# A change to a kernel

A Trainium2 kernel in raw Bass. Each change is traced through the code before it is run; then its result is given, and at the end why.

## The inputs

From the reference program:

~~~python
kernel_name = 'mk_flamingo_gated_d1_seqx_r4_226f30'
~~~

The reference program's inputs, by name, type and shape:

~~~text
x: float32 [4, 512, 256]
ctx_1024: float32 [4, 512, 256]
fside_BxSx3_0: float32 [4, 512, 3]
g_xattn: float32 [1]
g_ffn: float32 [1]
L0_xattn_Wq: float32 [256, 256]
L0_xattn_bq: float32 [256]
L0_xattn_Wk: float32 [256, 256]
L0_xattn_bk: float32 [256]
L0_xattn_Wv: float32 [256, 256]
L0_xattn_bv: float32 [256]
L0_xattn_Wo: float32 [256, 256]
L0_xattn_bo: float32 [256]
L0_xattn_dist_emb: float32 [33, 16]
L0_ffn_gate_w: float32 [16, 256]
L0_ffn_w1: float32 [16, 256, 128]
L0_ffn_w3: float32 [16, 256, 128]
L0_ffn_w2: float32 [16, 128, 256]
~~~

## The kernel

This version passes the check below. Parts that the changes do not touch are left out, as marked.

~~~python
from contextlib import ExitStack
import numpy as np
import concourse.bass as bass
from concourse import mybir
ALU = mybir.AluOpType
ACT = mybir.ActivationFunctionType
F32 = mybir.dt.float32
BF16 = mybir.dt.bfloat16
F16 = mybir.dt.float16
I32 = mybir.dt.int32
AX = mybir.AxisListType
RMAX = bass.bass_isa.ReduceOp.max
P = 128
B, S, D = 4, 512, 256
H, HD = 16, 16
NT = S // P
C = D // P
G = 4
NG = H // G
STEPS = B * NG
BINS = 32
FAR = 1e30
E, TOPK, INTER = 16, 4, 128
PARTS = 3
QPART = [0, 0, 1, 0, 2, 1]
KPART = [0, 1, 0, 2, 0, 1]
NPROD = len(QPART)
ROWS = NPROD * HD
NSLOT = 8
NROWS = ROWS + PARTS * NSLOT
KROWS = NROWS + PARTS
STACK_DMAS = 2 * NPROD + PARTS + 1
EPS = 1e-5
XS, WS = 64.0, 16.0
QSCALE = 1.0 / float(np.sqrt(HD))
NP_RING = 8
NE = G * NT
NM = 8
def step_units():
    order = []
    for i in range(NM // 2):
        order += [("e", 3 * i), ("e", 3 * i + 1), ("m", 2 * i), ("e", 3 * i + 2), ("m", 2 * i + 1)]
    return order + [("t", 0)] + [("e", e) for e in range(3 * NM // 2, NE)]
def extras(s):
    b, g = divmod(s, NG)
    if s == -1:
        return [("xT", 0), ("q", 0), ("k", 0), ("rk", 0), ("nr", 0)]
    out = []
    if g == 0:
        out.append(("v", b))
        if b >= 2:
            out.append(("sc", b - 2))
    if g == 1:
        if b + 1 < B:
            out.append(("xT", b + 1))
        if b >= 1:
            out.append(("wo", b - 1))
    if g == 2:
        if b + 1 < B:
            out.append(("rk", b + 1))
        if b >= 1:
            out.append(("nT", b - 1))
        if b + 1 < B:
            out += [("q", b + 1), ("k", b + 1), ("nr", b + 1)]
    if g == 3 and b >= 1:
        out.append(("lg", b - 1))
    return out
LATE = {0: [("sc", B - 2), ("wo", B - 1)], 2: [("nT", B - 1)], 3: [("lg", B - 1)], 6: [("sc", B - 1)]}
def ring_order():
    order = list(extras(-1)) + [("m", 0)] * NM + [("t", 0)]
    for s in range(STEPS):
        order += extras(s)
        if s + 1 < STEPS:
            order += [("m", s + 1)] * NM + [("t", s + 1)]
    for n in range(B * E):
        order += [("gu", n)] + LATE.get(n, [])
    return order
RING = {what: n for n, what in enumerate(ring_order())}
def bin_thresholds():
    def binned(d2):
        return np.float32(np.sqrt(d2)) / np.float32(5.0) * np.float32(BINS)
    out = np.zeros((1, BINS + 1), np.float32)
    for j in range(1, BINS + 1):
        t = np.float32((5.0 * j / BINS) ** 2)
        while binned(np.nextafter(t, np.float32(0))) >= j:
            t = np.nextafter(t, np.float32(0))
        while binned(t) < j:
            t = np.nextafter(t, np.float32(np.inf))
        out[0, j] = t
    return out
THRESHOLDS = bin_thresholds()
NEAR = float(THRESHOLDS[0, BINS])
def gated_block(nc, x, ctx_t, pos, pos_cols, g_x, g_f, wq, wk, bqk_cols, wv, bv, wo, bo, emb, emb_rows, gate_t,
                w1, w3, w2, nthr, slots, out_t):
    q_dram = nc.dram_tensor("q_parts", (C, PARTS, P, S), BF16, kind="Internal").ap()
    k_dram = nc.dram_tensor("k_parts", (C, PARTS, P, S), BF16, kind="Internal").ap()
    nq_dram = nc.dram_tensor("near_bias", (PARTS, P, S), BF16, kind="Internal").ap()
    nk_dram = nc.dram_tensor("near_keys", (P, S), BF16, kind="Internal").ap()
    sc_dram = nc.dram_tensor("scores", (E, B * S), F32, kind="Internal").ap()
    with ExitStack() as ctx:
        def sb(name, shape, dt=F32):
            return ctx.enter_context(nc.sbuf_tensor(name, shape, dt))
        def sem(name):
            return ctx.enter_context(nc.semaphore(name))
        W = [ctx.enter_context(nc.psum_tensor(f"W{i}", [P, 1024], F32)) for i in range(2)]
        SC = [ctx.enter_context(nc.psum_tensor(f"SC{i}", [P, S], F32)) for i in range(3)]
        O = ctx.enter_context(nc.psum_tensor("O", [P, S], F32))
        Y = [[SC[0], SC[1]], [SC[2], O]]
# ... lines 109 to 116 left out
        wq_sb, wk_sb, wv_sb = (sb(n, [P, C, D]) for n in ("wq_sb", "wk_sb", "wv_sb"))
# ... lines 118 to 129 left out
        before = sb("before", [P, P])
# ... lines 131 to 136 left out
        V = sb("V", [P, NT * H, 2 * HD])
        mneg = sb("mneg", [P, H, NT])
# ... lines 139 to 147 left out
        d2 = sb("d2", [P, 2, NT, S])
# ... lines 149 to 165 left out
        lg = sb("lg", [P, NT, E])
# ... lines 167 to 182 left out
        def w13(e):
            t = w13a[:, :] if e < 8 else w13b
            return t.rearrange("p (e l m i) -> p e l m i", e=8, l=2, m=4)[:, e % 8]
# ... lines 186 to 191 left out
        in_x = [sem(f"in_x{b}") for b in range(B)]
        stack_in = [sem(f"stack_in{c}") for c in range(C)]
        in_ctx, in_pos, in_qkw, in_bqk, in_vow = (sem(n) for n in "in_ctx in_pos in_qkw in_bqk in_vow".split())
# ... lines 195 to 197 left out
        w_full, w_free = sem("w_full"), sem("w_free")
        idents, wo_zero, ones_set, tabs_done, tg_done, npos_done = (
            sem(n) for n in "idents wo_zero ones_set tabs_done tg_done npos_done".split())
        veps_done, rstd_done, xn_done, yn_done, xb_done = (
            sem(n) for n in "veps_done rstd_done xn_done yn_done xb_done".split())
        qk_full, parts_done, v_done = (
            sem(n) for n in "qk_full parts_done v_done".split())
        parts_out = [sem(f"parts_out{i}") for i in range(2)]
        sq_done, d2_sum, d2_done, ext_done, extr_done, step_done = (
            sem(n) for n in "sq_done d2_sum d2_done ext_done extr_done step_done".split())
        m_done, m_split, m_in, qk_done, granted, exp_done, pv_done = (
            sem(n) for n in "m_done m_split m_in qk_done granted exp_done pv_done".split())
        oT_done, lg_done, lgexp_done, score_done, scT_done, sc_out = (
            sem(n) for n in "oT_done lg_done lgexp_done score_done scT_done sc_out".split())
        whi_done, wlo_done, silu_done, t1_done, act_done, w2_used = (
            sem(n) for n in "whi_done wlo_done silu_done t1_done act_done w2_used".split())
        near_tiles = sem("near_tiles")
        osb_done, out_done = sem("osb_done"), sem("out_done")
        nf_done, sel_done, rows_done, rows_out = (sem(n) for n in "nf_done sel_done rows_done rows_out".split())
        sq_neg = sem("sq_neg")
        dve_chain, pool_chain = sem("dve_chain"), sem("pool_chain")
        block = ctx.enter_context(nc.Block())
        EXPS = STEPS * NE
        def row(ap):
            return ap.rearrange("(o n) -> o n", o=1).broadcast_to([P, ap.shape[0]])
        @block.sync
        def _(sp):
            def load_x(b):
                sp.dma_start(x_sb[:, b * NT:(b + 1) * NT, :],
                             x[b].rearrange("(t p) d -> p t d", p=P)).then_inc(in_x[b], 16)
            def load_ctx(b):
                if b:
                    sp.wait_ge(w_full, RING["v", b - 1] + 1)
                sp.dma_start(cT[:, :, :], ctx_t[:, b * S:(b + 1) * S].rearrange("(c p) s -> p c s", p=P)
                             ).then_inc(in_ctx, 16)
            def load_pos(b):
                if b:
                    sp.wait_ge(sq_done, NT * b)
                sp.dma_start(pos_sb[:, :], pos[b:b + 1, :].broadcast_to([P, S * 3])).then_inc(in_pos, 16)
            def store_parts(b):
                if b:
                    sp.wait_ge(stack_in[1], 16 * STACK_DMAS * b)
                for i in range(2 * C):
                    n = 2 * C * b + i
                    sp.wait_ge(parts_done, n + 1)
                    sp.dma_start((k_dram if i >= C else q_dram)[i % C].rearrange("a p s -> p a s"),
                                 parts[:, n % 2, :, :]).then_inc(parts_out[n % 2], 16)
            def store_rows(b):
                sp.wait_ge(rows_done, b + 1)
                sp.dma_start(nk_dram, selT).then_inc(rows_out, 16)
                sp.dma_start(nq_dram.rearrange("a p s -> p a s"), nparts).then_inc(rows_out, 16)
            def load_stacks(b, c):
                for out in parts_out:
                    sp.wait_ge(out, 16 * C * (b + 1))
                if b:
                    sp.wait_ge(qk_done, NE * ((b - 1) * NG + 2 * c + 2))
                for stack, dram, order in ((Qst, q_dram, QPART), (Kst, k_dram, KPART)):
                    for g in range(NPROD):
# ... lines 256 to 268 left out
            def load_max_rows(s):
                g = s % NG
                sp.wait_ge(m_split, s + 1)
                for i in range(PARTS):
                    sp.dma_start(Qst[NROWS + i:NROWS + i + 1, G * g:G * g + G, :].rearrange(
                        "o h (t q) -> o (h t) q", q=P), mpart[:, g, i, :]).then_inc(m_in, 16)
            def store_scores(b):
                sp.wait_ge(scT_done, b + 1)
                sp.dma_start(sc_dram[:, b * S:(b + 1) * S], scT[:, :]).then_inc(sc_out, 16)
            load_x(0)
            load_ctx(0)
            for w, t in ((wq, wq_sb), (wk, wk_sb)):
                sp.dma_start(t[:, :, :], w.rearrange("(c p) n -> p c n", p=P)).then_inc(in_qkw, 16)
            load_pos(0)
            for b in range(1, B):
# ... lines 284 to 288 left out
            for s in range(-1, STEPS):
                b, g = divmod(s, NG)
                if s >= 0 and b + 1 < B:
                    if g == 1:
                        load_ctx(b + 1)
                        if b + 2 < B:
                            load_pos(b + 2)
                    if g == 2:
# ... lines 297 to 304 left out
            def load_expert(e):
                if e >= 2:
                    sp.wait_ge(wlo_done, e - 1)
                r = raw[:, e % 2, :]
                for i, w in enumerate((w1, w3)):
                    sp.dma_start(r[:, i * D:(i + 1) * D].rearrange("p (c i) -> p c i", c=C),
                                 w[e].rearrange("(c p) i -> p c i", p=P)).then_inc(in_raw[e % 2], 16)
                sp.dma_start(r[:, 2 * D:3 * D], w2[e]).then_inc(in_raw[e % 2], 16)
            def load_scores(n):
                b, e = divmod(n, E)
                if n == 0:
                    sp.wait_ge(qk_done, EXPS)
                if e == 0:
                    sp.wait_ge(sc_out, 16 * (b + 1))
                if n >= 3:
                    sp.wait_ge(t1_done, n - 2)
                sp.dma_start(sbc[:, n % 3, :], sc_dram[e:e + 1, b * S:(b + 1) * S].broadcast_to([P, S])
                             ).then_inc(in_scores[n % 3], 16)
            def store_out(b):
                sp.wait_ge(osb_done, b + 1)
                sp.dma_start(out_t[:, b * S:(b + 1) * S].rearrange("(c p) s -> p c s", p=P),
                             osb[:, :, :]).then_inc(out_done, 16)
# ... lines 327 to 341 left out
        def _(pool):
            links = [0]
            def link(ins):
                links[0] += 1
                ins.then_inc(pool_chain, 1)
                pool.wait_ge(pool_chain, links[0])
# ... lines 348 to 362 left out
            def power():
                powers[0] += 1
                pool.wait_ge(veps_done, powers[0])
                pool.tensor_tensor(rstd[:, :], veps[:, :], nhalf[:, :], ALU.pow).then_inc(rstd_done, 1)
            def split(n):
                pool.wait_ge(qk_full, n + 1)
                if n >= 2:
                    pool.wait_ge(parts_out[n % 2], 16 * (n // 2))
                h, m, l = (parts[:, n % 2, k, :] for k in range(PARTS))
                v = qk32[:, n % 2, :]
                link(pool.tensor_scalar(h, v, 1.0, 1.0, ALU.mult, ALU.mult))
                link(pool.tensor_tensor(v, v, h, ALU.subtract))
                link(pool.tensor_scalar(m, v, 1.0, 1.0, ALU.mult, ALU.mult))
                pool.tensor_tensor(l, v, m, ALU.subtract).then_inc(parts_done, 1)
            def distances(b):
                if b >= 2:
                    pool.wait_ge(step_done, (b - 1) * NG)
                for r in range(NT):
                    n = b * NT + r
                    pool.wait_ge(sq_done, n + 1)
                    o = d2[:, b % 2, r, :]
                    link(pool.tensor_tensor(o, sq[:, 0, :], sq[:, 1, :], ALU.add))
                    pool.tensor_tensor(o, sq[:, 2, :], o, ALU.subtract).then_inc(d2_sum, 1)
                    pool.wait_ge(d2_sum, n + 1)
                    own = o[:, r * P:(r + 1) * P]
                    pool.affine_select(out=own, in_=own, compare_op=ALU.not_equal, fill=-FAR, base=0,
                                       pattern=[[-1, P]], channel_multiplier=1).then_inc(d2_done, 1)
            def reduce_extremes(b):
                pool.wait_ge(ext_done, b + 1)
                pool.partition_all_reduce(extr[:, :], ext[:, :], P, RMAX).then_inc(extr_done, 1)
            def residual(b):
                pool.wait_ge(xn_done, b + 1)
                if b == 0:
                    pool.wait_ge(tabs_done, 1)
                xs = x_sb[:, b * NT:(b + 1) * NT, :]
                pool.tensor_tensor(xs, xs, bo_sb[:, None, :].broadcast_to([P, NT, D]), ALU.add).then_inc(xb_done, 1)
            power()
            distances(0)
            reduce_extremes(0)
            residual(0)
            for s in range(STEPS):
                b, g = divmod(s, NG)
                if g == 0 and b + 1 < B:
                    power()
                    distances(b + 1)
                    residual(b + 1)
                if g == 1:
                    if b >= 1:
                        power()
                    if b + 1 < B:
                        reduce_extremes(b + 1)
                if g == 2 and b + 1 < B:
                    for n in range(2 * C * (b + 1), 2 * C * (b + 2)):
                        split(n)
            for n in range(B * E):
                if n == 1:
                    power()
                pool.wait_ge(silu_done, n + 1)
                pool.wait_ge(in_scores[n % 3], 16 * (n // 3 + 1))
                if n >= 2:
                    pool.wait_ge(act_done, n - 1)
                pool.tensor_tensor(t1[:, n % 2, :], sg[:, n % 2, :], sbc[:, n % 3, :], ALU.mult).then_inc(t1_done, 1)
        @block.scalar
        def _(act):
            act.dma_start(npos[:, :, :], pos_cols).then_inc(in_small, 16)
            act.dma_start(bqk[:, :, :], bqk_cols).then_inc(in_bqk, 16)
            act.dma_start(tg[:, 0:1], row(g_x)).then_inc(in_gates, 16)
            act.dma_start(tg[:, 1:2], row(g_f)).then_inc(in_gates, 16)
# ... lines 431 to 448 left out
            def squares(n):
                act.wait_ge(in_pos, 16 * (n // NT + 1))
                if n:
                    act.wait_ge(d2_sum, n)
                v = pos_sb[:, :].rearrange("p (s a) -> p a s", a=3)
                for a in range(3):
                    ins = nc.scalar.activation(sq[:, a, :], v[:, a, :], ACT.Square, bias=npos[:, n, a:a + 1])
                ins.then_inc(sq_neg, 1)
                act.wait_ge(sq_neg, n + 1)
                nc.scalar.mul(sq[:, 2, :], sq[:, 2, :], -1.0).then_inc(sq_done, 1)
            def router_exp(b):
                act.wait_ge(lg_done, b + 1)
                nc.scalar.activation(pe[:, :, 0:E], lg[:, :, :], ACT.Exp, scale=1.0 / (XS * WS)).then_inc(lgexp_done, 1)
# ... lines 462 to 476 left out
            def split_high(e):
                act.wait_ge(in_raw[e % 2], 48 * (e // 2 + 1))
                if e == 0:
                    act.wait_ge(pv_done, STEPS * NT)
                if e == 8:
                    act.wait_ge(step_done, STEPS)
                nc.scalar.activation(w13(e)[:, 0, :, :], raw[:, e % 2, 0:2 * D].rearrange("p (m i) -> p m i", i=P),
                                     ACT.Copy, scale=WS)
                nc.scalar.activation(w2s[:, e, 0, :], raw[:, e % 2, 2 * D:3 * D], ACT.Copy, scale=WS).then_inc(whi_done, 1)
# ... lines 486 to 498 left out
        def _(dve):
            links, w, norms = [0], [0], [0]
            def link(ins):
                links[0] += 1
                ins.then_inc(dve_chain, 1)
                dve.wait_ge(dve_chain, links[0])
            def slot():
                dve.wait_ge(w_full, w[0] + 1)
                return W[w[0] % 2]
            def used(ins):
                w[0] += 1
                ins.then_inc(w_free, 1)
            def norm_stats(b):
                for t in range(NT):
                    ins = dve.bn_stats(st[:, t, :], x_sb[:, b * NT + t, :])
                link(ins)
                for t in range(NT):
                    ins = dve.bn_aggr(mv[:, t, :], st[:, t, :])
                link(ins)
                dve.tensor_scalar(veps[:, :], mv[:, :, 1], EPS, None, ALU.add).then_inc(veps_done, 1)
            def normalise(b, scale, done):
                norms[0] += 1
                dve.wait_ge(rstd_done, norms[0])
                if scale != 1.0:
                    link(dve.tensor_scalar(rstd[:, :], rstd[:, :], scale, None, ALU.mult))
                for t in range(NT):
                    ins = dve.tensor_scalar(xn[:, t, :], x_sb[:, b * NT + t, :], mv[:, t, 0:1], rstd[:, t:t + 1],
                                            ALU.subtract, ALU.mult)
                ins.then_inc(done, 1)
            def extremes(b):
                dve.wait_ge(d2_done, NT * (b + 1))
                if b:
                    dve.wait_ge(extr_done, b)
                for r in range(NT):
                    ins = dve.max(m8[:, r, :], d2[:, b % 2, r, :])
                link(ins)
                dve.tensor_scalar(nf[:, 0:NT], m8[:, :, 0], -NEAR, None, ALU.is_gt).then_inc(nf_done, 1)
                dve.tensor_reduce(ext[:, 0:1], m8[:, :, 0], AX.X, ALU.max)
                link(dve.scalar_tensor_tensor(out=near8[:, :, :], in0=m8[:, :, :], scalar=-NEAR, in1=m8[:, :, :],
                                              op0=ALU.is_gt, op1=ALU.mult))
                dve.tensor_reduce(ext[:, 1:2], near8[:, :, :], AX.XY, ALU.min, negate=True).then_inc(ext_done, 1)
            many = {}
            def choose_slots(b, t):
                link(dve.tensor_scalar(few[:, 0:1], t[:, NT:NT + 1], NSLOT + 0.5, None, ALU.is_lt))
                link(dve.tensor_scalar(few[:, 1:2], few[:, 0:1], 1.0, None, ALU.is_lt))
                dve.tensor_copy(flags[:, b, 0:1], few[:, 1:2])
                link(dve.tensor_scalar(nslot[:, :], nf[:, 0:NT], few[:, 0:1], None, ALU.mult))
                link(dve.scalar_tensor_tensor(out=nslot[:, :], in0=t[:, 0:NT], scalar=1.0, in1=nslot[:, :],
                                              op0=ALU.add, op1=ALU.mult))
                dve.tensor_tensor(sel.rearrange("p (t n) -> p t n", t=NT), nslot[:, :, None].broadcast_to([P, NT, P]),
                                  slot_of[:, None, :].broadcast_to([P, NT, P]), ALU.is_equal).then_inc(sel_done, 1)
            def near_rows(b, t):
# ... lines 551 to 562 left out
                with dve.If(any_ > 0):
# ... lines 564 to 573 left out
                    split_parts(nparts, brow)
                dve.drain().then_inc(rows_done, 1)
            def split_parts(out, v):
                for i in range(PARTS):
                    dve.tensor_copy(out[:, i, :], v)
                    dve.drain()
                    if i + 1 < PARTS:
                        dve.tensor_tensor(v, v, out[:, i, :], ALU.subtract)
                        dve.drain()
            def correct(tile, b, r, h):
                dist = d2[:, b % 2, bass.ds(r, 1), :].rearrange("p a q -> p (a q)")
                with dve.Fori(1, BINS + 1) as j:
                    dve.tensor_scalar(btmp, dist, nthr_sb[:, bass.ds(j, 1)], gtab[:, bass.ds(j * H + h, 1)],
                                      ALU.is_gt, ALU.mult)
                    dve.drain()
                    dve.tensor_tensor(tile, tile, btmp, ALU.add)
                    dve.drain()
            def row_max(s, qt, pair, tile):
                h = G * (s % NG) + 2 * pair
                out = mneg[:, h:h + 2, bass.ds(qt, 1)].rearrange("p h o -> p (h o)")
                return dve.tensor_reduce(out, tile[:, :].rearrange("p (h k) -> p h k", h=2), AX.X, ALU.max, negate=True)
            def exp_tile(s, e, bank):
                b, g = divmod(s, NG)
                dve.wait_ge(qk_done, e + (s * NE + 1))
                dve.sem_inc(near_tiles, 1)
                correct(SC[bank][:, :], b, e // G, e % G + G * g)
                dve.drain().then_inc(granted, 1)
            def max_slot(s, i, k, base):
                b, g = divmod(s, NG)
                dve.wait_ge(w_full, i * 2 + (base + k + 1))
                dve.sem_inc(near_tiles, 1)
                t = W[(base + k) % 2]
                with dve.If(many[b] > 0):
                    for h in range(2):
                        correct(t[:, h * S:(h + 1) * S], b, i, G * g + 2 * k + h)
                row_max(s, i, k, t)
                dve.drain().then_inc(w_free, 1)
            def grant(s):
                with dve.If(many[s // NG] < 1):
                    dve.sem_inc(granted, NE)
            def units(s):
                b, nb = max(s, 0) // NG, min(s + 1, STEPS - 1) // NG
                base = w[0]
                with dve.If(many[b] + many[nb] > 0):
                    with dve.Fori(0, NM // 2) as i:
                        for k in range(2):
                            if s >= 0:
                                with dve.If(many[b] > 0):
                                    for j in ((0, 1), (2,))[k]:
                                        exp_tile(s, i * 3 + j, (s * NE + j) % 3)
                            if s + 1 < STEPS:
                                max_slot(s + 1, i, k, base)
                with dve.Else():
                    for m in range(NM if s + 1 < STEPS else 0):
                        dve.wait_ge(w_full, base + m + 1)
                        row_max(s + 1, m // 2, m % 2, W[(base + m) % 2]).then_inc(w_free, 1)
                if s + 1 < STEPS:
                    w[0] = base + NM
                    dve.drain().then_inc(m_done, 1)
                    max_parts(s + 1)
                if s >= 0:
                    with dve.If(many[b] > 0):
                        for e in range(3 * NM // 2, NE):
                            exp_tile(s, e, (s * NE + e) % 3)
                if 0 <= s < STEPS - 1:
                    grant(s + 1)
                dve.drain().then_inc(step_done, 1)
            def max_parts(s):
                g = s % NG
                t = slot()[0:H, 0:P]
                link(dve.tensor_copy(mpart[:, g, 0, :], t))
                for i in range(1, PARTS):
                    link(dve.tensor_tensor(mtmp[:, :], t if i == 1 else mtmp[:, :], mpart[:, g, i - 1, :], ALU.subtract))
                    if i + 1 < PARTS:
                        link(dve.tensor_copy(mpart[:, g, i, :], mtmp[:, :]))
                dve.tensor_copy(mpart[:, g, PARTS - 1, :], mtmp[:, :]).then_inc(m_split, 1)
                w[0] += 1
                dve.drain().then_inc(w_free, 1)
            def norm_out(s):
                dve.wait_ge(pv_done, NT * (s + 1))
                q3 = rec[:, :].rearrange("p (q d) -> p q d", d=32)
                link(dve.transpose(rec[:, :], O[:, :]))
                link(dve.reciprocal(rs[:, :], q3[:, :, HD]))
                link(dve.tensor_tensor(q3, q3, rs[:, :, None].broadcast_to([P, S // 32, 32]), ALU.mult))
                dve.transpose(oT[:, s % NG, :], rec[:, :]).then_inc(oT_done, 1)
                dve.wait_ge(oT_done, s + 1)
            def router(b):
                def per_token(v):
                    return v[:, :, None].broadcast_to([P, NT, E])
# ... lines 663 to 680 left out
            def extra(kind, b):
# ... lines 682 to 686 left out
                if kind == "rk":
                    choose_slots(b, t)
                    w[0] += 1
                    dve.drain().then_inc(w_free, 1)
                elif kind == "nr":
                    near_rows(b, t)
                    w[0] += 1
                    dve.drain().then_inc(w_free, 1)
                elif kind == "xT":
                    used(dve.tensor_copy(xnT[:, :, :].rearrange("p c s -> p (c s)"), t[:, :]))
                elif kind == "q" or kind == "k":
                    i = "qk".index(kind)
                    for c in range(C):
                        n = 2 * C * b + C * i + c
                        if n >= 2:
                            dve.wait_ge(parts_done, n - 1)
                        ins = dve.tensor_scalar(qk32[:, n % 2, :], t[:, c * S:(c + 1) * S], bqk[:, i, c:c + 1],
                                                (QSCALE, 1.0)[i], ALU.add, ALU.mult).then_inc(qk_full, 1)
                        if b == 0:
                            if n >= 2:
                                dve.wait_ge(parts_out[n % 2], 16 * (n // 2))
                            dve.drain()
                            split_parts(parts[:, n % 2, :, :], qk32[:, n % 2, :])
                            dve.drain().then_inc(parts_done, 1)
                    w[0] += 1
                    dve.drain().then_inc(w_free, 1)
                elif kind == "v":
                    dve.wait_ge(pv_done, NT * NG * b) if b else dve.wait_ge(ones_set, 1)
                    used(dve.tensor_tensor(V[:, :, 0:HD].rearrange("p (t h) d -> p t h d", t=NT),
                                           t[:, :].rearrange("p (t h d) -> p t h d", t=NT, h=H),
# ... lines 717 to 753 left out
            dve.tensor_tensor(grow[:, 1:], erow[:, 0:BINS], erow[:, 1:BINS + 1], ALU.subtract)
            dve.tensor_scalar(bo_sb[:, :], bo_sb[:, :], tg[:, 0:1], None, ALU.mult).then_inc(tabs_done, 1)
            normalise(0, 1.0, xn_done)
            for h in range(H):
# ... lines 758 to 763 left out
            dve.scalar_tensor_tensor(out=gate_h[:, 1, :, :], in0=gate_sb[:, :, :], scalar=WS, in1=gate_h[:, 0, :, :],
                                     op0=ALU.mult, op1=ALU.subtract).then_inc(tabs_done, 1)
            dve.wait_ge(in_bqk, 16)
            for kind, b in extras(-1):
                if kind == "rk":
                    extremes(0)
                extra(kind, b)
            grant(0)
            units(-1)
            dve.wait_ge(in_vow, 16 * 6)
            for s in range(STEPS):
                b, g = divmod(s, NG)
                for kind, eb in extras(s):
                    extra(kind, eb)
                if s >= 1:
                    norm_out(s - 1)
                if b + 1 < B:
                    if g == 0:
                        dve.wait_ge(in_x[b + 1], 16)
                        norm_stats(b + 1)
                    if g == 1:
                        extremes(b + 1)
                units(s)
                if g == 0 and b + 1 < B:
                    normalise(b + 1, 1.0, xn_done)
                if g == 1 and b >= 1:
                    normalise(b - 1, XS, yn_done)
            def split_low(e):
                dve.wait_ge(whi_done, e + 1)
                r = raw[:, e % 2, :]
                dve.scalar_tensor_tensor(out=w13(e)[:, 1, :, :].rearrange("p m i -> p (m i)"), in0=r[:, 0:2 * D], scalar=WS,
                                         in1=w13(e)[:, 0, :, :].rearrange("p m i -> p (m i)"), op0=ALU.mult, op1=ALU.subtract)
                dve.scalar_tensor_tensor(out=w2s[:, e, 1, :], in0=r[:, 2 * D:3 * D], scalar=WS, in1=w2s[:, e, 0, :],
                                         op0=ALU.mult, op1=ALU.subtract).then_inc(wlo_done, 1)
            def result(b):
                dve.wait_ge(w2_used, E * (b + 1))
                if b:
                    dve.wait_ge(out_done, 16 * b)
                for c in range(C):
                    ins = dve.tensor_scalar(osb[:, c, :], Y[b % 2][c][:, :], 1.0 / WS, None, ALU.mult)
                ins.then_inc(osb_done, 1)
# ... lines 805 to 827 left out
        def _(pe_):
            mm, w, o_n = nc.tensor.matmul, [0], [0]
            def slot():
                if w[0] >= 2:
                    pe_.wait_ge(w_free, w[0] - 1)
                return W[w[0] % 2]
            def full(ins):
                w[0] += 1
                ins.then_inc(w_full, 1)
            def transposes(t):
                for c in range(C):
                    for k in range(NT):
                        ins = nc.tensor.transpose(t[:, c * S + k * P:c * S + (k + 1) * P], xn[:, k, c * P:(c + 1) * P],
                                                  ident[:, :])
                full(ins)
            def extra(kind, b):
                if kind == "xT":
                    pe_.wait_ge(xn_done, b + 1)
                elif kind == "q":
                    pe_.wait_ge(w_free, RING["xT", b] + 1)
                    if b == 0:
                        pe_.wait_ge(in_qkw, 32)
                elif kind == "k":
                    pe_.wait_ge(in_ctx, 16 * (b + 1))
                elif kind == "v" and b == 0:
                    pe_.wait_ge(in_vow, 16 * 6)
                elif kind == "wo":
                    pe_.wait_ge(oT_done, NG * (b + 1))
                elif kind == "nT":
                    pe_.wait_ge(yn_done, b + 1)
                elif kind == "lg":
                    pe_.wait_ge(w_free, RING["nT", b] + 1)
                    pe_.wait_ge(tabs_done, 2)
                elif kind == "sc":
                    pe_.wait_ge(score_done, b + 1)
                elif kind == "rk":
                    pe_.wait_ge(nf_done, b + 1)
                elif kind == "nr":
                    pe_.wait_ge(sel_done, b + 1)
# ... lines 867 to 912 left out
            def exp_scores(s, e):
                b, g = divmod(s, NG)
                n, r, h = s * NE + e, e // G, G * g + e % G
                if e == 0:
                    pe_.wait_ge(m_in, 16 * PARTS * (s + 1))
                if n >= 3:
                    pe_.wait_ge(exp_done, n - 2)
                mm(SC[n % 3][:, :], Kst[0:KROWS, h, r * P:(r + 1) * P], Qst[0:KROWS, h, :], start=True, stop=False,
                   skip_group_check=True)
                for i in range(2):
                    ins = mm(SC[n % 3][:, r * P:(r + 1) * P], ident_h[:, :], diag[:, i, h, :], start=False,
                             stop=(i == 1), skip_group_check=True)
                ins.then_inc(qk_done, 1)
            def max_scores(s, m):
                b, g = divmod(s, NG)
                r = m // 2
                if m == 0 and g % 2 == 0:
                    pe_.wait_ge(stack_in[g // 2], 16 * STACK_DMAS * (b + 1))
                t = slot()
                for i in range(2):
                    h = G * g + 2 * (m % 2) + i
                    mm(t[:, i * S:(i + 1) * S], Qst[0:NROWS, h, r * P:(r + 1) * P], Kst[0:NROWS, h, :],
                       start=True, stop=False, skip_group_check=True)
                    ins = mm(t[:, i * S + r * P:i * S + (r + 1) * P], ident_h[:, :], diag[:, 0, h, :],
                             start=False, stop=True, skip_group_check=True)
                full(ins)
            def max_transpose(s):
                pe_.wait_ge(m_done, s + 1)
                g = s % NG
                full(nc.tensor.transpose(slot()[0:H, 0:P], mneg[:, G * g:G * g + G, :].rearrange("p h t -> p (h t)"),
                                         ident[:, :]))
            def values(s, r):
                b, g = divmod(s, NG)
                if r == 0:
                    if s:
                        pe_.wait_ge(oT_done, s)
                    if g == 0:
                        pe_.wait_ge(w_free, RING["v", b] + 1)
                pe_.wait_ge(exp_done, s * NE + (r + 1) * G)
                for j in range(G):
                    n = s * NE + r * G + j
                    ins = mm(O[32 * j:32 * j + 32, :], V[:, r * H + G * g + j, :], pr[:, n % NP_RING, :],
                             start=(r == 0), stop=(r == NT - 1), skip_group_check=True)
                ins.then_inc(pv_done, 1)
            pe_.wait_ge(idents, 1)
            for kind, b in extras(-1):
                extra(kind, b)
            pe_.wait_ge(tabs_done, 2)
            pe_.wait_ge(ones_set, 1)
            for s in range(-1, STEPS):
                late = s >= 1
                if s >= 0:
                    for kind, b in extras(s):
                        extra(kind, b)
                        if late:
                            values(s - 1, NT - 1)
                            late = False
                for kind, i in step_units():
                    if kind == "e" and s >= 0:
                        exp_scores(s, i)
                        if i == 1 and late:
                            values(s - 1, NT - 1)
                        if i % G == 1 and i > G:
                            values(s, i // G - 1)
                    if kind == "m" and s + 1 < STEPS:
                        max_scores(s + 1, i)
                    if kind == "t" and s + 1 < STEPS:
                        max_transpose(s + 1)
            def gate_up(n):
                b, e = divmod(n, E)
                if b == 0:
                    pe_.wait_ge(wlo_done, e + 1)
                if e == 0:
                    pe_.wait_ge(w_free, RING["nT", b] + 1)
                t = slot()
                for m in range(2):
                    pairs = [(c, i, j) for c in range(C) for i, j in ((0, 0), (0, 1), (1, 0))]
                    for k, (c, i, j) in enumerate(pairs):
                        ins = mm(t[:, m * S:(m + 1) * S], w13(e)[:, i, C * m + c, :], x2T[:, j, c, b * S:(b + 1) * S],
                                 start=(k == 0), stop=(k == len(pairs) - 1))
                full(ins)
# ... lines 994 to 1022 left out
def kernel(**inputs):
# ... lines 1024 to 1027 left out
    given = {
# ... lines 1029 to 1031 left out
        "pos_cols": pos_.reshape(B * NT, P, 3).transpose(1, 0, 2),
        "g_x": a["g_xattn"], "g_f": a["g_ffn"],
        "wq": a["L0_xattn_Wq"], "wk": a["L0_xattn_Wk"],
        "bqk_cols": np.stack([a["L0_xattn_bq"].reshape(C, P), a["L0_xattn_bk"].reshape(C, P)]).transpose(2, 0, 1),
        "wv": a["L0_xattn_Wv"], "bv": a["L0_xattn_bv"], "wo": a["L0_xattn_Wo"], "bo": a["L0_xattn_bo"],
        "emb": a["L0_xattn_dist_emb"], "emb_rows": np.tile(a["L0_xattn_dist_emb"].T, (NSLOT, 1)), "gate_t": a["L0_ffn_gate_w"].T,
        "w1": a["L0_ffn_w1"], "w3": a["L0_ffn_w3"], "w2": a["L0_ffn_w2"], "nthr": -THRESHOLDS,
# ... lines 1039 to 1042 left out
    for name, v in given.items():
        v = np.ascontiguousarray(v)
        arrays[f"in_{name}"] = v
        args[name] = nc.dram_tensor(f"in_{name}", v.shape, mybir.dt.from_np(v.dtype), kind="ExternalInput").ap()
    args["out_t"] = nc.dram_tensor("out_t", (D, B * S), F32, kind="ExternalOutput").ap()
# ... lines 1048 to 1051 left out
~~~

## The check

Each version is built for the chip and then run in the instruction-level simulator with its race detector on. The run must end, and the outputs must be finite and agree with the reference within bounds. A version can fail by a data race, a semaphore race, a deadlock, NaN or inf, wrong values, a read of memory that it has not written, or a refusal by the build. The simulator fills memory that was never written with NaN and refuses most reads of bytes that still belong to an earlier tile.

## Change 1, to the kernel above

~~~diff
--- before.py
+++ after.py
@@ -36,42 +36,29 @@
 NP_RING = 8
 NE = G * NT
 NM = 8
-def step_units():
+def step_units(s):
     order = []
     for i in range(NM // 2):
-        order += [("e", 3 * i), ("e", 3 * i + 1), ("m", 2 * i), ("e", 3 * i + 2), ("m", 2 * i + 1)]
-    return order + [("t", 0)] + [("e", e) for e in range(3 * NM // 2, NE)]
-def extras(s):
+        order += [("x", i), ("m", 2 * i), ("e", 2 * i), ("m", 2 * i + 1), ("e", 2 * i + 1)]
+    order += [("t", 0), ("x", NM // 2)] + [("e", e) for e in range(NM, NE)]
+    drop = "e" if s < 0 else "m t" if s == STEPS - 1 else ""
+    return [u for u in order if u[0] not in drop.split()]
+def extras(s, place):
     b, g = divmod(s, NG)
     if s == -1:
-        return [("xT", 0), ("q", 0), ("k", 0), ("rk", 0), ("nr", 0)]
-    out = []
-    if g == 0:
-        out.append(("v", b))
-        if b >= 2:
-            out.append(("sc", b - 2))
-    if g == 1:
-        if b + 1 < B:
-            out.append(("xT", b + 1))
-        if b >= 1:
-            out.append(("wo", b - 1))
-    if g == 2:
-        if b + 1 < B:
-            out.append(("rk", b + 1))
-        if b >= 1:
-            out.append(("nT", b - 1))
-        if b + 1 < B:
-            out += [("q", b + 1), ("k", b + 1), ("nr", b + 1)]
-    if g == 3 and b >= 1:
-        out.append(("lg", b - 1))
-    return out
+        return {0: [("k", 0), ("xT", 0), ("q", 0), ("rk", 0), ("nr", 0)]}.get(place, [])
+    prev, nxt = b >= 1, b + 1 < B
+    return [(kind, c) for where, at, kind, c, there in (
+        (0, 0, "v", b, True), (0, 1, "sc", b - 2, b >= 2), (0, 2, "wo", b - 1, prev),
+        (1, 0, "k", b + 1, nxt), (1, 2, "xT", b + 1, nxt), (1, 3, "rk", b + 1, nxt), (1, 4, "nr", b + 1, nxt),
+        (2, 0, "q", b + 1, nxt), (2, 1, "nT", b - 1, prev), (3, 1, "lg", b - 1, prev),
+    ) if (where, at) == (g, place) and there]
 LATE = {0: [("sc", B - 2), ("wo", B - 1)], 2: [("nT", B - 1)], 3: [("lg", B - 1)], 6: [("sc", B - 1)]}
 def ring_order():
-    order = list(extras(-1)) + [("m", 0)] * NM + [("t", 0)]
-    for s in range(STEPS):
-        order += extras(s)
-        if s + 1 < STEPS:
-            order += [("m", s + 1)] * NM + [("t", s + 1)]
+    order = []
+    for s in range(-1, STEPS):
+        for kind, i in step_units(s):
+            order += extras(s, i) if kind == "x" else [(kind, s + 1)] if kind in "mt" else []
     for n in range(B * E):
         order += [("gu", n)] + LATE.get(n, [])
     return order
@@ -240,7 +227,7 @@
                 for i in range(2 * C):
                     n = 2 * C * b + i
                     sp.wait_ge(parts_done, n + 1)
-                    sp.dma_start((k_dram if i >= C else q_dram)[i % C].rearrange("a p s -> p a s"),
+                    sp.dma_start((q_dram if i >= C else k_dram)[i % C].rearrange("a p s -> p a s"),
                                  parts[:, n % 2, :, :]).then_inc(parts_out[n % 2], 16)
             def store_rows(b):
                 sp.wait_ge(rows_done, b + 1)
@@ -275,9 +262,9 @@
             def store_scores(b):
                 sp.wait_ge(scT_done, b + 1)
                 sp.dma_start(sc_dram[:, b * S:(b + 1) * S], scT[:, :]).then_inc(sc_out, 16)
+            load_ctx(0)
             load_x(0)
-            load_ctx(0)
-            for w, t in ((wq, wq_sb), (wk, wk_sb)):
+            for w, t in ((wk, wk_sb), (wq, wq_sb)):
                 sp.dma_start(t[:, :, :], w.rearrange("(c p) n -> p c n", p=P)).then_inc(in_qkw, 16)
             load_pos(0)
             for b in range(1, B):
@@ -289,8 +276,9 @@
             for s in range(-1, STEPS):
                 b, g = divmod(s, NG)
                 if s >= 0 and b + 1 < B:
+                    if g == 0:
+                        load_ctx(b + 1)
                     if g == 1:
-                        load_ctx(b + 1)
                         if b + 2 < B:
                             load_pos(b + 2)
                     if g == 2:
@@ -406,14 +394,13 @@
                     power()
                     distances(b + 1)
                     residual(b + 1)
-                if g == 1:
-                    if b >= 1:
-                        power()
-                    if b + 1 < B:
+                if g == 0 and b >= 1:
+                    power()
+                if g in (1, 2) and b + 1 < B:
+                    for n in range(2 * C * (b + 1) + C * (g - 1), 2 * C * (b + 1) + C * g):
+                        split(n)
+                    if g == 1:
                         reduce_extremes(b + 1)
-                if g == 2 and b + 1 < B:
-                    for n in range(2 * C * (b + 1), 2 * C * (b + 2)):
-                        split(n)
             for n in range(B * E):
                 if n == 1:
                     power()
@@ -581,7 +568,7 @@
                         dve.tensor_tensor(v, v, out[:, i, :], ALU.subtract)
                         dve.drain()
             def correct(tile, b, r, h):
-                dist = d2[:, b % 2, bass.ds(r, 1), :].rearrange("p a q -> p (a q)")
+                dist = d2[:, b % 2, r, :]
                 with dve.Fori(1, BINS + 1) as j:
                     dve.tensor_scalar(btmp, dist, nthr_sb[:, bass.ds(j, 1)], gtab[:, bass.ds(j * H + h, 1)],
                                       ALU.is_gt, ALU.mult)
@@ -590,54 +577,73 @@
                     dve.drain()
             def row_max(s, qt, pair, tile):
                 h = G * (s % NG) + 2 * pair
-                out = mneg[:, h:h + 2, bass.ds(qt, 1)].rearrange("p h o -> p (h o)")
-                return dve.tensor_reduce(out, tile[:, :].rearrange("p (h k) -> p h k", h=2), AX.X, ALU.max, negate=True)
-            def exp_tile(s, e, bank):
+                return dve.tensor_reduce(mneg[:, h:h + 2, qt], tile[:, :].rearrange("p (h k) -> p h k", h=2), AX.X, ALU.max, negate=True)
+            def exp_tile(s, e):
                 b, g = divmod(s, NG)
-                dve.wait_ge(qk_done, e + (s * NE + 1))
-                dve.sem_inc(near_tiles, 1)
-                correct(SC[bank][:, :], b, e // G, e % G + G * g)
+                n = s * NE + e
+                dve.wait_ge(qk_done, n + 1)
+                correct(SC[n % 3][:, :], b, e // G, e % G + G * g)
                 dve.drain().then_inc(granted, 1)
-            def max_slot(s, i, k, base):
+            def max_slot(s, m, near):
                 b, g = divmod(s, NG)
-                dve.wait_ge(w_full, i * 2 + (base + k + 1))
-                dve.sem_inc(near_tiles, 1)
-                t = W[(base + k) % 2]
-                with dve.If(many[b] > 0):
-                    for h in range(2):
-                        correct(t[:, h * S:(h + 1) * S], b, i, G * g + 2 * k + h)
-                row_max(s, i, k, t)
-                dve.drain().then_inc(w_free, 1)
+                t = slot()
+                if near:
+                    with dve.If(many[b] > 0):
+                        for h in range(2):
+                            correct(t[:, h * S:(h + 1) * S], b, m // 2, G * g + 2 * (m % 2) + h)
+                used(row_max(s, m // 2, m % 2, t))
             def grant(s):
                 with dve.If(many[s // NG] < 1):
                     dve.sem_inc(granted, NE)
+            def tiles(s, near):
+                for kind, i in step_units(s):
+                    if kind == "x" and 0 < i < NM // 2:
+                        for what, b in extras(s, i):
+                            extra(what, b)
+                        between(s, i)
+                    if kind == "m":
+                        max_slot(s + 1, i, near)
+                    if kind == "e" and near and i < NM:
+                        with dve.If(many[s // NG] > 0):
+                            exp_tile(s, i)
             def units(s):
                 b, nb = max(s, 0) // NG, min(s + 1, STEPS - 1) // NG
-                base = w[0]
+                before_ = w[0], links[0], norms[0]
                 with dve.If(many[b] + many[nb] > 0):
-                    with dve.Fori(0, NM // 2) as i:
-                        for k in range(2):
-                            if s >= 0:
-                                with dve.If(many[b] > 0):
-                                    for j in ((0, 1), (2,))[k]:
-                                        exp_tile(s, i * 3 + j, (s * NE + j) % 3)
-                            if s + 1 < STEPS:
-                                max_slot(s + 1, i, k, base)
+                    tiles(s, True)
+                after = w[0], links[0], norms[0]
+                w[0], links[0], norms[0] = before_
                 with dve.Else():
-                    for m in range(NM if s + 1 < STEPS else 0):
-                        dve.wait_ge(w_full, base + m + 1)
-                        row_max(s + 1, m // 2, m % 2, W[(base + m) % 2]).then_inc(w_free, 1)
+                    tiles(s, False)
+                assert after == (w[0], links[0], norms[0])
                 if s + 1 < STEPS:
-                    w[0] = base + NM
                     dve.drain().then_inc(m_done, 1)
                     max_parts(s + 1)
                 if s >= 0:
+                    for what, c in extras(s, NM // 2):
+                        extra(what, c)
                     with dve.If(many[b] > 0):
-                        for e in range(3 * NM // 2, NE):
-                            exp_tile(s, e, (s * NE + e) % 3)
+                        for e in range(NM, NE):
+                            exp_tile(s, e)
                 if 0 <= s < STEPS - 1:
                     grant(s + 1)
                 dve.drain().then_inc(step_done, 1)
+            def between(s, place):
+                b, g = divmod(s, NG)
+                if s < 0:
+                    return
+                if place == 0 and g == 0 and b + 1 < B:
+                    dve.wait_ge(in_x[b + 1], 16)
+                    norm_stats(b + 1)
+                if place == 1:
+                    if g == 0 and b + 1 < B:
+                        normalise(b + 1, 1.0, xn_done)
+                    if s >= 1:
+                        norm_out(s - 1)
+                    if g == 1 and b + 1 < B:
+                        extremes(b + 1)
+                if place == 3 and g == 1 and b >= 1:
+                    normalise(b - 1, XS, yn_done)
             def max_parts(s):
                 g = s % NG
                 t = slot()[0:H, 0:P]
@@ -695,13 +701,13 @@
                 elif kind == "xT":
                     used(dve.tensor_copy(xnT[:, :, :].rearrange("p c s -> p (c s)"), t[:, :]))
                 elif kind == "q" or kind == "k":
-                    i = "qk".index(kind)
+                    i = "kq".index(kind)
                     for c in range(C):
                         n = 2 * C * b + C * i + c
                         if n >= 2:
                             dve.wait_ge(parts_done, n - 1)
                         ins = dve.tensor_scalar(qk32[:, n % 2, :], t[:, c * S:(c + 1) * S], bqk[:, i, c:c + 1],
-                                                (QSCALE, 1.0)[i], ALU.add, ALU.mult).then_inc(qk_full, 1)
+                                                (1.0, QSCALE)[i], ALU.add, ALU.mult).then_inc(qk_full, 1)
                         if b == 0:
                             if n >= 2:
                                 dve.wait_ge(parts_out[n % 2], 16 * (n // 2))
@@ -764,7 +770,9 @@
             dve.scalar_tensor_tensor(out=gate_h[:, 1, :, :], in0=gate_sb[:, :, :], scalar=WS, in1=gate_h[:, 0, :, :],
                                      op0=ALU.mult, op1=ALU.subtract).then_inc(tabs_done, 1)
             dve.wait_ge(in_bqk, 16)
-            for kind, b in extras(-1):
+            for kind, b in extras(-1, 0):
+                if kind == "xT":
+                    dve.wait_ge(xn_done, 1)
                 if kind == "rk":
                     extremes(0)
                 extra(kind, b)
@@ -772,22 +780,10 @@
             units(-1)
             dve.wait_ge(in_vow, 16 * 6)
             for s in range(STEPS):
-                b, g = divmod(s, NG)
-                for kind, eb in extras(s):
-                    extra(kind, eb)
-                if s >= 1:
-                    norm_out(s - 1)
-                if b + 1 < B:
-                    if g == 0:
-                        dve.wait_ge(in_x[b + 1], 16)
-                        norm_stats(b + 1)
-                    if g == 1:
-                        extremes(b + 1)
+                for kind, b in extras(s, 0):
+                    extra(kind, b)
+                between(s, 0)
                 units(s)
-                if g == 0 and b + 1 < B:
-                    normalise(b + 1, 1.0, xn_done)
-                if g == 1 and b >= 1:
-                    normalise(b - 1, XS, yn_done)
             def split_low(e):
                 dve.wait_ge(whi_done, e + 1)
                 r = raw[:, e % 2, :]
@@ -845,10 +841,10 @@
                     pe_.wait_ge(xn_done, b + 1)
                 elif kind == "q":
                     pe_.wait_ge(w_free, RING["xT", b] + 1)
+                elif kind == "k":
+                    pe_.wait_ge(in_ctx, 16 * (b + 1))
                     if b == 0:
                         pe_.wait_ge(in_qkw, 32)
-                elif kind == "k":
-                    pe_.wait_ge(in_ctx, 16 * (b + 1))
                 elif kind == "v" and b == 0:
                     pe_.wait_ge(in_vow, 16 * 6)
                 elif kind == "wo":
@@ -955,28 +951,27 @@
                              start=(r == 0), stop=(r == NT - 1), skip_group_check=True)
                 ins.then_inc(pv_done, 1)
             pe_.wait_ge(idents, 1)
-            for kind, b in extras(-1):
-                extra(kind, b)
-            pe_.wait_ge(tabs_done, 2)
-            pe_.wait_ge(ones_set, 1)
             for s in range(-1, STEPS):
                 late = s >= 1
-                if s >= 0:
-                    for kind, b in extras(s):
-                        extra(kind, b)
-                        if late:
-                            values(s - 1, NT - 1)
-                            late = False
-                for kind, i in step_units():
-                    if kind == "e" and s >= 0:
+                for kind, i in step_units(s):
+                    if kind == "x":
+                        for what, b in extras(s, i):
+                            extra(what, b)
+                            if late:
+                                values(s - 1, NT - 1)
+                                late = False
+                        if s == -1 and i == 0:
+                            pe_.wait_ge(tabs_done, 2)
+                            pe_.wait_ge(ones_set, 1)
+                    if kind == "e":
                         exp_scores(s, i)
                         if i == 1 and late:
                             values(s - 1, NT - 1)
                         if i % G == 1 and i > G:
                             values(s, i // G - 1)
-                    if kind == "m" and s + 1 < STEPS:
+                    if kind == "m":
                         max_scores(s + 1, i)
-                    if kind == "t" and s + 1 < STEPS:
+                    if kind == "t":
                         max_transpose(s + 1)
             def gate_up(n):
                 b, e = divmod(n, E)
@@ -1032,7 +1027,7 @@
         "pos_cols": pos_.reshape(B * NT, P, 3).transpose(1, 0, 2),
         "g_x": a["g_xattn"], "g_f": a["g_ffn"],
         "wq": a["L0_xattn_Wq"], "wk": a["L0_xattn_Wk"],
-        "bqk_cols": np.stack([a["L0_xattn_bq"].reshape(C, P), a["L0_xattn_bk"].reshape(C, P)]).transpose(2, 0, 1),
+        "bqk_cols": np.stack([a["L0_xattn_bk"].reshape(C, P), a["L0_xattn_bq"].reshape(C, P)]).transpose(2, 0, 1),
         "wv": a["L0_xattn_Wv"], "bv": a["L0_xattn_bv"], "wo": a["L0_xattn_Wo"], "bo": a["L0_xattn_bo"],
         "emb": a["L0_xattn_dist_emb"], "emb_rows": np.tile(a["L0_xattn_dist_emb"].T, (NSLOT, 1)), "gate_t": a["L0_ffn_gate_w"].T,
         "w1": a["L0_ffn_w1"], "w3": a["L0_ffn_w3"], "w2": a["L0_ffn_w2"], "nthr": -THRESHOLDS,
~~~

### Trace

1. The hunks, in order.
- `step_units(s)`: units are now `x0 m0 e0 m1 e1 x1 m2 e2 m3 e3 x2 m4 e4 m5 e5 x3 m6 e6 m7 e7 t x4 e8..e15`, with e dropped for s=-1 and m/t dropped for s=15.
- `extras(s, place)` and `ring_order`: the extras are spread over places 0 to 4 of a step; ring W0/W1.
- SP: `store_parts` swaps q and k, `load_ctx` comes first and moves to g==0, wk before wq (`cT`, `in_ctx`, `in_qkw`, `parts_out`).
- Pool: the second `power` moves to g==0, splits go over g 1 and 2, `reduce_extremes` goes after the k splits.
- DVE: `correct`, `row_max`, `exp_tile`, `max_slot` become static; `near_tiles` increments go; `tiles`, `between` added; norms, `norm_out`, `extremes` move inside the step (`O`, `oT`, `xn`, `mv`, `d2`).
- DVE `extra`: q/k index and scale swapped; `bqk_cols` swapped on the host.
- PE: `extra` waits swapped for k/q; the main loop handles "x" units, with `late` and `values`.

2. Ring order. Do DVE and PE take W slots in the same sequence? PE walks x0, m0, m1, x1, ..., m7, t, x4. DVE runs `extras(s, 0)`, then `tiles` with x1..x3 and m0..m7, then `max_parts` for t, then `extras(s, NM // 2)`. `ring_order` walks the same `step_units`. For s=-1, place 0 gives k, xT, q, rk, nr on all sides. For s=15 only lg at place 1 remains. The counts agree, and the If/Else copies reset `w`, `links`, `norms` and assert equality.

3. q/k swap. `i = "kq".index(kind)` gives k the numbers 4b, 4b+1 and q 4b+2, 4b+3. Scale is `(1.0, QSCALE)[i]`, the host bias stack has bk first, and the store sends i<2 to `k_dram`. All four swap together. PE's first k waits `in_ctx` 16 and `in_qkw` 32, which covers both weights.

4. `cT`. `load_ctx(b+1)` at g==0 waits `w_full` ≥ `RING["v", b] + 1`. v(b) sits at (0,0), k(b) was earlier, and k(b+1) at (1,0) waits `in_ctx` 16(b+2). The overwrite is ordered after both readers.

5. Parts. At b+1=1: k uses n=4,5 in step 1; `split(4)` waits `parts_out[0]` ≥ 32, which q part n=2 of batch 0 supplies. q uses n=6,7 in step 2; DVE waits `parts_done` ≥ 5, which split(4) gives. `split(6)` needs the k store, which the SP issues in `store_parts` (its call site is left out). No printed wait makes a cycle: step 1's `m_split` does not depend on that store.

6. Norms. In (b, g=0): stats(b+1) at place 0, `normalise(b+1)` at place 1, wo at place 2 (its DVE part is left out), and `normalise(b-1)` at (1,3). Pool's order is power, distances, residual, power. `residual` waits `xn_done` b+2, given at place 1, before the second `power` is needed. xT(b+1) at (1,2) has been consumed by DVE from W before `xn` is rewritten at (1,3). This one holds.

7. oT. wo(b-1) at (0,2) waits `oT_done` ≥ 4b; `norm_out(4b-1)` runs at place 1 of that step. `values(s, 0)` is at e5 and waits `oT_done` ≥ s, supplied at place 1 of s. No cycle.

8. The PE loop and `late`. The lines are `late = s >= 1`, then under x: `extra(what, b)`, `if late: values(s - 1, NT - 1); late = False`, and under e: `if i == 1 and late: values(s - 1, NT - 1)`. The e line does not clear `late`. In the old loop every extra came before any e unit, so that did no harm. Is there now an extra after e1 in a step with none at place 0?
- s=1 (b0 g1): k at place 0 clears it. s=2: q clears. s=3: place 1 lg needs b≥1, so no extras; values once at e1.
- s=4: v clears. s=5: k. s=6: q clears.
- s=7 (b1 g3): place 0 is empty. At e1, `values(6, 3)` is issued and `late` stays True. At x1, `extras(7, 1)` = `[("lg", 0)]`; after it, `late` is still True, so `values(6, 3)` is issued a second time.
The same happens at s=11, s=14 (nT 2 at place 1, no q for b=3) and s=15.

9. What does the repeat do at s=7? Its four matmuls have `start=False` since r=3, `stop=True`, and write `O[32*j:32*j+32, :]`. Their wait is `exp_done` ≥ 6·16+16=112, already met. The accumulate bits were set by the first pass, so per the Trainium skill's PSUM page a matmul without the clearing flag adds where the bit is set: the last key block of step 6 enters O twice. `pv_done` goes from 28 to 29.

10. Is DVE's read of O ordered with the repeat? `between(7, 1)` calls `norm_out(6)`, whose wait is `pv_done` ≥ `NT * (s + 1)` = 28. The first `values(6, 3)` meets it. Before that DVE handles lg, whose W slot is filled by PE's lg matmuls, issued ahead of the repeat. So neither wait covers the repeat. DVE's next `w_full` wait is m2's, after `norm_out`. In the other direction the repeat waits on no `oT_done`; that wait stands only under `if r == 0`. The router body is left out, but nothing printed there gives a signal from the repeat, whose only increment is `pv_done`.

11. Hence `dve.transpose(rec[:, :], O[:, :])` and the repeated PE writes to the whole of bank O have no order between them. The skill's PSUM page adds that a TensorE write and a VectorE read of the same bank and quadrant together is a collision. If timing separates them, O is either read before the repeat or after it, and in the latter case the sum and denominator both carry the last block twice, giving finite wrong values.

12. Remaining places. The surplus `pv_done` also lets later waits pass one group early (v at b=2 waits 32, `norm_out(7)` waits 32, reached after `values(7, 2)`), which widens the same fault. `pr` slots 4..7 at s=7 are rewritten only after scores e4..e7, which PE issues after the repeat. `mneg[:, h:h + 2, qt]` and `d2[:, b % 2, r, :]` are static forms of the same bytes. `near_tiles` has no printed waiter.

13. Weighing: the unordered O access at s=7 exists on every schedule and comes before any output is compared. The wrong sum and the early `pv_done` passes follow it. The forecast is a data race on PSUM bank O between PE's second `values(6, 3)` and DVE's `norm_out(6)`, with wrong values as the next possibility.

Verdict before the run: it fails with a data race (chance of passing: 3 in 100).

### Result

The version failed with a data race.

~~~text
PsumBankConflict: PSUM bank conflict (core 0): DVE READ(O) and the earlier PE WRITE(O) both use PSUM bank 7, partitions 0-31, and nothing orders them: the earlier instruction is PE instruction #878 and engine DVE is only synchronized with PE instructions through #877.
Prior Instruction I-19929 :  PE Matmult wait:S[exp_done]>=112 out=[dt.float32@O_set:[[512, 32], [1, 512]]] in=[dt.float32@pr_set+2048:[[4096, 128], [1, 512]], dt.float32@V_set+1792:[[2048, 128], [1, 32]]] start_tensor_calc=False stop_tensor_calc=True tile_size=(128, 32) tile_position=(0, 0) 
Current Instruction I-10607 : DVE StreamTranspose wait:S[pv_done]>=28 out=[dt.float32@rec_set:[[512, 128], [1, 512]]] in=[dt.float32@O_set:[[512, 128], [1, 512]]]  update:S[dve_chain]++1
~~~

## Trying a fix

Step 8 found it. `exp_done` ≥ 112, `pr_set+2048` (slot 108 % 8 = 4) and `V_set+1792` ((3·16+8)·32) identify the repeated `values(6, 3)`, PE #878. DVE waits `pv_done` ≥ 28, ordering it only through #877. Clearing `late` at e1 removes every repeat.

~~~diff
--- before.py
+++ after.py
@@ -968,4 +968,5 @@
                         if i == 1 and late:
                             values(s - 1, NT - 1)
+                            late = False
                         if i % G == 1 and i > G:
                             values(s, i // G - 1)
~~~

Each step's last value group is now issued once, so `pv_done` is again 4 per step and `norm_out(6)` waits on the last write to O. The same line mends s=11, 14 and 15. No wait or buffer is added. What remains is a second fault that the repeat hid, such as an ordering cycle or race in left-out ACT or SP lines after the extras moved; the printed counts show none. Chance of passing: 82 in 100.

The patched version passed the check.

Two readings of the message in the try need correcting. The wait and the two operand offsets fit both issues of `values(6, 3)`; what marks #878 as the repeat is that it lies past everything that `pv_done` ≥ 28 covers. That wait orders DVE only through the first issue. PE issues the lg matmuls between the two issues, so the order through #877 must come from a later signal, by step 10 the `w_full` increment of the lg slot; DVE's wait for it is in left-out lines of `extra`.

The pass confirms that the repeated group was the fault this check met, and that the printed and left-out parts raise no second one in the simulator; the patched version was not run on a chip. The patch cures the fault: one assignment removes the surplus matmuls and their `pv_done` increment. It adds no wait and gives up none of the interleaving. The other call, under `if kind == "x":`, already cleared `late`, so no printed place is left to mend.

## Why change 1 failed

The rule is in the message: two engines on one PSUM bank and the same partitions, with nothing ordering them. The Trainium skill's PSUM page says that a TensorE write overlapping a VectorE read there raises a collision and can return wrong data. A chip is exposed as well: even without overlap, a late read takes key block 3 twice, since `start=False` accumulates. Before the change every extra preceded the first "e" unit, so `late` had no reader after e1.

The trace in hindsight. The forecast was right. Step 8 decided it by following `late` past e1 to x1 at s=7; steps 9 and 10 gave 112 and 28, both in the message. The result settles step 10's open doubt: nothing in the left-out lines that ran before the read orders the repeat. Step 10 placed the lg matmuls ahead of the repeat from printed calls, which fits #877 and #878. Step 5's no-cycle claim leaned on an unprinted `store_parts` call site; the patched version keeps that order and ends. The surplus `pv_done` of step 12 is real in the failing code (28 + 1 + 3 = 32 after `values(7, 2)`) and disappears with the repeat; its harm was not run separately.

To carry over. When work that used to precede a loop is interleaved into it, follow every once-only flag through each iteration, the ones with an empty first place above all, and check that each branch that does the deferred work also clears the flag wherever it can be read again before it is next set. A repeated accumulating matmul adds again and, where it carries an increment, also raises its semaphore once too often.
